# A change to a kernel

A Trainium2 kernel in raw Bass. Each change is traced through the code before it is run; then its result is given, and at the end why.

## The inputs

From the reference program:

~~~python
kernel_name = 'mk_xattn_ffn_d1_seqx_r4_22b2cf'
~~~

The reference program's inputs, by name, type and shape:

~~~text
x: float32 [16, 256, 256]
ctx_1024: float32 [16, 120, 256]
L0_xattn_Wq: float32 [256, 256]
L0_xattn_bq: float32 [256]
L0_xattn_Wk: float32 [256, 256]
L0_xattn_bk: float32 [256]
L0_xattn_Wv: float32 [256, 256]
L0_xattn_bv: float32 [256]
L0_ffn_Wr: float32 [8, 256]
L0_ffn_br: float32 [8]
L0_ffn_W1: float32 [8, 1024, 256]
L0_ffn_b1: float32 [8, 1024]
L0_ffn_W2: float32 [8, 256, 1024]
L0_ffn_b2: float32 [8, 256]
L0_ffn_ln_w: float32 [256]
L0_ffn_ln_b: float32 [256]
~~~

## The kernel

This version passes the check below. Parts that the changes do not touch are left out, as marked.

~~~python
from contextlib import ExitStack
import concourse.bass as bass
from concourse import mybir
F32 = mybir.dt.float32
F16 = mybir.dt.float16
BF16 = mybir.dt.bfloat16
I32 = mybir.dt.int32
U32 = mybir.dt.uint32
ALU = mybir.AluOpType
ACT = mybir.ActivationFunctionType
AX = mybir.AxisListType
P = 128
EPS_LN = 1e-5
EPS_FFN = 1e-12
W_SCALE = 64.0
def at_least(eng, sem, n):
    if not (isinstance(n, int) and n <= 0):
        eng.wait_ge(sem, n)
def alone(eng, sem, n, tally):
    if not (isinstance(n, int) and n <= 0):
        eng.wait_ge(sem, n)
        eng.sem_inc(tally, 1)
def build(nc, x, ctx_in, Wq, bq, Wk, bk, Wv, bv, Wr, br, W1, b1, W2, b2, ln_w, ln_b, out):
    NB, SQ, D = x.shape
    SK = ctx_in.shape[1]
    E, FF, _ = W1.shape
    KD = D // P
    KF = FF // P
    TJ = SQ // P
    NT = NB * TJ
    TOK = NB * SQ
    TOPK = 2
    TB = 2
    BT = TB * P
    BLOCKS = TOPK * TOK // BT + E - 1
    PER_EXPERT = TOK // BT
    TABLE = E * PER_EXPERT + E
    UNITS = TABLE * TB
    SCALE = float(D) ** -0.5
    assert KD == 2 and TJ == 2 and NB == 2 * E and BLOCKS % 2 == 1 and SK <= P
    slot_table = nc.dram_tensor("slot_table", (UNITS * P, 2), I32).ap()
    tokens_dram = nc.dram_tensor("tokens_dram", (TOK, D), F32).ap()
    expert_rows = nc.dram_tensor("expert_rows", (TOPK * TOK + UNITS * P, D), F32).ap()
# ... lines 44 to 52 left out
    with ExitStack() as stack:
        def sb(name, shape, dt=F32):
            return stack.enter_context(nc.sbuf_tensor(name, shape, dt))
        def sem(name):
            return stack.enter_context(nc.semaphore(name))
        def sem2(name):
            return [sem(f"{name}{i}") for i in range(2)]
        WE = KF * D
        w1hi = sb("w1hi", [P, E * WE], F16)
# ... lines 62 to 67 left out
        before = sb("before", [P, P], BF16)
# ... lines 69 to 71 left out
        minus_half = sb("minus_half", [P, 2, TJ])
        ids = sb("ids", [P, NT * TOPK, 2], I32)
        mt = sb("mt", [P, KD, D])
        wv_ext = sb("wv_ext", [P, KD, D + 1])
# ... lines 76 to 80 left out
        b1t = sb("b1t", [P, E * KF])
        stage = [sb(f"stage{i}", [P, KF * D]) for i in range(2)]
        late_lo = w2lo[:, (E - 2) * WE:].bitcast(F32)
        late_hi = w2hi[:, (E - 2) * WE:].bitcast(F32)
# ... lines 85 to 90 left out
        PADS = -(-UNITS // P)
        pad_rows = [late_hi[:, 1024 + 2 * P * i:1024 + 2 * P * (i + 1)].bitcast(I32).rearrange("p (q c) -> p q c", c=2)
                    for i in range(PADS)]
        ctx_sb = [sb(f"ctx_sb{i}", [P, D]) for i in range(2)]
# ... lines 95 to 102 left out
        xnt = sb("xnt", [P, KD, SQ])
        work = sb("work", [P, KD * SQ + 2 * KD * SK + 2 * D + 2 * SK + TJ * SK + TJ * P])
        cut = [0]
        def piece(rows, cols):
            cut[0] += cols
            return work[0:rows, cut[0] - cols:cut[0]]
        xn2t = piece(P, KD * SQ).rearrange("p (k q) -> p k q", k=KD)
        ctxt = piece(P, KD * SK).rearrange("p (k s) -> p k s", k=KD)
# ... lines 111 to 113 left out
        top = sb("top", [P, TJ])
        neg = sb("neg", [P, TJ])
        probs = piece(P, TJ * SK).rearrange("p (j s) -> p j s", j=TJ)
        psum_p = sb("psum_p", [P, TJ])
        rinv = sb("rinv", [P, TJ])
        pt = piece(SK, TJ * P).rearrange("p (j q) -> p j q", j=TJ)
        lg = sb("lg", [P, TJ, E])
        mx = sb("mx", [P, TJ, E])
        ix = sb("ix", [P, TJ, E], U32)
        ixf = sb("ixf", [P, TJ, TOPK])
        oh = sb("oh", [P, TJ, TOPK, E])
        chosen = sb("chosen", [P, TJ, E], BF16)
        seen = sb("seen", [P, E], BF16)
        slot_e = sb("slot_e", [P, TJ, E])
        prod = sb("prod", [P, TJ, TOPK, E])
        slotf = sb("slotf", [P, TJ * TOPK])
        slots = [sb(f"slots{i}", [P, TJ * TOPK], I32) for i in range(2)]
        rows_now = [sb(f"rows_now{i}", [P, TJ * TOPK, 2], I32) for i in range(2)]
        vals = sb("vals", [P, NB, TJ, TOPK])
        gate = sb("gate", [P, NB, TJ, TOPK])
        gexp = stage[0][:, 900:900 + NT]
        gsum = stage[0][:, 950:950 + NT]
        jota = sb("jota", [P, BLOCKS])
        passed = stage[0][:, 0:BLOCKS * E].rearrange("p (t e) -> p t e", e=E)
        skipped = stage[0][:, 1024:1024 + BLOCKS * E].rearrange("p (t e) -> p t e", e=E)
        endb = [stage[0][:, 320 + E * i:320 + E * (i + 1)] for i in range(4)]
        cnt, nblk_i = (stage[0][:, 400 + E * i:400 + E * (i + 1)].bitcast(I32) for i in range(2))
        nblk = stage[0][:, 400 + 2 * E:400 + 3 * E]
        eidf = stage[0][:, 600:600 + BLOCKS]
        firstf = stage[0][:, 700:700 + BLOCKS]
        rowf = stage[0][:, 800:800 + BLOCKS]
        eid = sb("eid", [P, BLOCKS], I32)
        woff = sb("woff", [1, BLOCKS], I32)
        row = sb("row", [1, BLOCKS], I32)
        idx_all = work[:, E * D:E * D + 2 * TB * BLOCKS].bitcast(I32).rearrange("p (t j c) -> p t j c", j=TB, c=2)
        gidx = [sb(f"gidx{i}", [P, TB], I32) for i in range(2)]
        sidx = [sb(f"sidx{i}", [P, TB], I32) for i in range(2)]
        b1s = [sb(f"b1s{i}", [P, KF]) for i in range(2)]
        b2_bc = work[:, 0:E * D]
        lnw_bc, lnb_bc = ctx_sb[0], ctx_sb[1]
        lnb_parts = ctx_sb[1][0:3, 0:D // 2].bitcast(BF16)
        lnb_split = [stage[1][0:3, D * i:D * i + D // 2].bitcast(BF16) for i in range(3)]
        lnb_rest = [stage[1][0:3, D * i:D * (i + 1)] for i in range(3, 7)]
        xg, y_sb = xn, xn2
        xparts = xnt[:, :, :].rearrange("p k q -> p (k q)").bitcast(F16).rearrange("p (i k q) -> p i k q", i=2, k=KD)
        xhi, xlo = xparts[:, 0, :, :], xparts[:, 1, :, :]
        h32 = stage[0][:, :]
        hhi = stage[1][:, 0:KF * P].bitcast(F16)
        hlo = stage[1][:, KF * P:2 * KF * P].bitcast(F16)
        def by_batch(t):
            return t[:, :].bitcast(F32).rearrange("p (b j d) -> p b j d", b=NB, j=TJ)
        first, second = by_batch(w1hi), by_batch(w2lo)
        w1lo_f = w1lo[:, :].bitcast(F32).rearrange("p (n d) -> p n d", d=D)
# ... lines 167 to 174 left out
        bank = [stack.enter_context(nc.psum_tensor(f"bank{i}", [P, 512], F32)) for i in range(8)]
# ... lines 176 to 189 left out
        HB = len(f_h)
# ... lines 191 to 260 left out
        out_mm = sem("out_mm")
        stats3 = sem("stats3")
        rn3_ready = sem("rn3_ready")
        zn_ready = sem("zn_ready")
        zw_ready = sem("zw_ready")
        o_ready = sem("o_ready")
        stored = sem2("stored")
        norm_self = sem("norm_self")
        tally_dve = sem("tally_dve")
        tally_pool = sem("tally_pool")
        stats_self = sem("stats_self")
        max_self = sem("max_self")
        top_self = sem("top_self")
        slot_self = sem("slot_self")
        z_self = sem("z_self")
        block = stack.enter_context(nc.Block())
        N_SMALL = 6
        PEEL = 8
        GROUPS = 3
        LATE = 4
        ROUTED = 64
        def group_of(t, project, i):
            if project is not None and i < GROUPS:
                m, p = project
                return GROUPS * (2 * m + p) + i, (i + p) % 2, p, p, m, i
            if isinstance(t, int) and NB < t <= NB + LATE:
                r = t - NB - 1
                return GROUPS * NB + 4 * r + i, i % 2, r % 2, r // 2, 4 * (r % 2) + i, GROUPS
            return None
        def steps(eng, step, last):
            def one(m, u):
                back = []
                for d in range(6):
                    t = 2 * m + u
                    inside = not isinstance(t, int) or 0 <= t - d < NB
                    back.append((m - (d + 1 - u) // 2, (u + d) % 2) if inside else None)
                step(2 * m + u, u, *back)
            for t in range(PEEL):
                one(t // 2, t % 2)
            with eng.Fori(PEEL // 2, NB // 2) as m:
                one(m, 0)
                one(m, 1)
            for t in range(NB, NB + last):
                one(t // 2, t % 2)
        @block.sync
        def _(sp):
            def load_rows_in(m, p):
                b = 2 * m + p
                at_least(sp, x_loaded[p], 16 * m)
                sp.dma_start(x1[:, bass.ds(b, 1), :, :].rearrange("p a j d -> p (a j) d"), x_v[:, bass.ds(b, 1), :, :].rearrange("p a j d -> p (a j) d")).then_inc(x_loaded[p], 16)
                at_least(sp, ctxt_mm, b - 1)
                sp.dma_start(ctx_sb[p][0:SK, :], ctx_v[:, bass.ds(b, 1), :].rearrange("p a d -> p (a d)")).then_inc(ctx_loaded[p], 16)
            def load_weights(m, p):
                b = 2 * m + p
                at_least(sp, w_mm, GROUPS * (b - 1))
                if p:
                    dst = stage[1][:, :].rearrange("p (k f) -> p k f", k=KD)[:, :, 0:GROUPS * 2 * P]
                    src = w2_v[:, bass.ds(m, 1), :, 0:GROUPS * 2 * P]
                else:
                    dst = stage[0][:, 0:GROUPS * 2 * D].rearrange("p (c d) -> p c d", d=D)
                    src = w1_v[:, bass.ds(m, 1), 0:GROUPS * 2, :]
                sp.dma_start(dst, src.rearrange("p a c d -> p (a c) d")).then_inc(w_loaded[p], 16)
            def load_late(r):
                sp.wait_ge(w_mm, GROUPS * (NB - 1) if r == 0 else GROUPS * NB + 4 * (r - 1))
                e = slice(4 * (r % 2), 4 * (r % 2) + 4)
                if r < 2:
                    dst = stage[r % 2][:, :].rearrange("p (e c d) -> p e c d", e=4, d=D)
                    src = w1_v[:, e, GROUPS * 2:, :]
                else:
                    dst = stage[r % 2][:, :].rearrange("p (e k f) -> p e k f", e=4, k=KD)
                    src = w2_v[:, e, :, GROUPS * 2 * P:]
                for a in range(4):
                    ins = sp.dma_start(dst[:, a], src[:, a]).then_inc(w_loaded[r % 2], 16)
            for w, src in enumerate((Wq, Wk, Wv)):
                sp.dma_start(wqkv[:, w, :, :], src.rearrange("(k p) d -> p k d", p=P)).then_inc(proj_w_loaded, 16)
            with nc.allow_non_contiguous_dma(reason="two short bias columns"):
                sp.dma_start(bqk[:, 0, :], bq.rearrange("(k p) -> p k", p=P)).then_inc(small_loaded, 16)
                sp.dma_start(bqk[:, 1, :], bk.rearrange("(k p) -> p k", p=P)).then_inc(small_loaded, 16)
            sp.dma_start(wr_in, Wr).then_inc(small_loaded, 16)
            sp.dma_start(b1_in, b1.rearrange("e (c p) -> (e c) p", p=P)).then_inc(small_loaded, 16)
            sp.dma_start(bv_bc[:, :], bv.partition_broadcast(P)).then_inc(small_loaded, 16)
            sp.dma_start(br_bc[:, :], br.partition_broadcast(P)).then_inc(small_loaded, 16)
            load_rows_in(0, 0)
            load_weights(0, 0)
            load_rows_in(0, 1)
            sp.wait_ge(consts_pool, 1)
            for i in range(PADS):
                n = min(P, UNITS - i * P)
                sp.dma_start(table_v[i * P:i * P + n, :], pad_rows[i][0:n].rearrange("p q c -> p (q c)")).then_inc(table_blank, 16)
            load_weights(0, 1)
            def step(t, u, measure, project, attend, renorm, route, publish):
                ahead = measure is not None and not (isinstance(t, int) and t < 2)
                if ahead:
                    load_rows_in(*measure)
                if isinstance(t, int) and NB <= t < NB + LATE:
                    load_late(t - NB)
                if route is not None:
                    mr, pr = route
                    r = 2 * mr + pr
                    sp.wait_ge(xn2_ready, r + 1)
                    sp.dma_start(tok_v[:, bass.ds(r, 1), :, :].rearrange("p a j d -> p (a j) d"), xn2[pr][:, :, :]).then_inc(xn2_stored[pr], 16)
                if ahead:
                    load_weights(*measure)
            steps(sp, step, 4)
            sp.wait_ge(ctxt_mm, NB)
            sp.dma_start(lnb_bc[:, :], ln_b.partition_broadcast(P)).then_inc(shift_loaded, 16)
            for p in range(2):
                sp.wait_ge(published[p], ROUTED * NB // 2)
            sp.wait_ge(blocks_ready, 1)
            def load_rows(m, p):
                j = 2 * m + p
                at_least(sp, idx_loaded[p], 16 * m)
                r = sp.value_load(row[0:1, bass.ds(j, 1)], min_val=0, max_val=TABLE - 1)
                sp.dma_start(idx_all[:, bass.ds(j, 1), :, :].rearrange("p a j c -> p (a j c)"),
                             slot_table[bass.ds(r * BT, BT), :].rearrange("(p j) c -> p (j c)", j=TB)).then_inc(idx_loaded[p], 16)
            for p in range(2):
                load_rows(0, p)
            sp.dma_start(b2_bc, b2.rearrange("e d -> (e d)").partition_broadcast(P)).then_inc(late_loaded, 16)
            sp.dma_start(lnw_bc[:, :], ln_w.partition_broadcast(P)).then_inc(late_loaded, 16)
            with sp.Fori(1, BLOCKS // 2) as m:
                load_rows(m, 0)
                load_rows(m, 1)
            load_rows(BLOCKS // 2, 0)
            sp.wait_ge(y_mm, HB * BLOCKS)
            sp.wait_ge(scattered[0], 16 * TB * (BLOCKS // 2 + 1))
            sp.wait_ge(scattered[1], 16 * TB * (BLOCKS // 2))
            def load_pair(m, p):
                at_least(sp, rows_loaded[p], 32 * m)
                for dst, src in ((first, first_v), (second, second_v)):
                    sp.dma_start(dst[:, bass.ds(2 * m + p, 1), :, :].rearrange("p a j d -> p (a j) d"),
                                 src[:, bass.ds(2 * m + p, 1), :, :].rearrange("p a j d -> p (a j) d")).then_inc(rows_loaded[p], 16)
# ... lines 392 to 400 left out
        def _(pool):
# ... lines 402 to 417 left out
            nc.gpsimd.iota(slot0[:, :], [[TOK, E]], base=0, channel_multiplier=0, allow_small_or_imprecise_dtypes=True)
            nc.gpsimd.iota(jota[:, :], [[1, BLOCKS]], base=0, channel_multiplier=0, allow_small_or_imprecise_dtypes=True)
            nc.gpsimd.iota(ids[:, :, 0], [[P, NT], [0, TOPK]], base=0, channel_multiplier=1)
            nc.gpsimd.iota(ids[:, :, 1], [[P, NT], [TOK, TOPK]], base=0, channel_multiplier=1).then_inc(consts_pool, 1)
            tick = [1]
            def then_self(ins):
                tick[0] += 1
                ins.then_inc(pool_self, 1)
                pool.wait_ge(pool_self, tick[0])
            def norm(count, mean, var, nmu, ve, half, scale, shift, eps, ready):
                nc.gpsimd.tensor_scalar(nmu, mean, -1.0, None, ALU.mult)
                nc.gpsimd.tensor_scalar(ve, var, eps, None, ALU.add).then_inc(norm_self, 1)
                pool.wait_ge(norm_self, 2 * count + 1)
                nc.gpsimd.tensor_tensor(scale, ve, half, ALU.pow).then_inc(norm_self, 1)
                pool.wait_ge(norm_self, 2 * count + 2)
                nc.gpsimd.tensor_tensor(shift, nmu, scale, ALU.mult).then_inc(ready, 1)
            def step(t, u, measure, project, attend, renorm, route, publish):
                if measure is not None or renorm is not None:
                    w = slice(0 if measure is not None else 1, 2 if renorm is not None else 1)
                    at_least(pool, xn_ready, min(t - 1, NB) if isinstance(t, int) else t - 1)
                    at_least(pool, xn2_ready, t - 4)
                    alone(pool, stats_ready, t + 1, tally_pool)
# ... lines 440 to 446 left out
                if publish is not None:
                    m, p = publish
                    b = 2 * m + p
                    n = TJ * TOPK
                    if isinstance(b, int) and b == 0:
                        pool.wait_ge(table_blank, 16 * PADS)
                    at_least(pool, published[p], ROUTED * m)
# ... lines 454 to 475 left out
            def give(m, p):
                j = 2 * m + p
                at_least(pool, scattered[p], 16 * TB * m)
                nc.gpsimd.tensor_copy(sidx[p][:, :], idx_all[:, bass.ds(j, 1), :, 1].rearrange("p a j -> p (a j)")).then_inc(sidx_ready, 1)
                pool.wait_ge(sidx_ready, j + 1)
                alone(pool, y_ready, j + 1, tally_pool)
                for t in range(TB):
                    nc.gpsimd.indirect_dma_start(
                        out=expert_rows, out_offset=bass.IndirectOffsetOnAxis(ap=sidx[p][:, t:t + 1], axis=0),
                        in_=y_sb[p][:, t, :], in_offset=None).then_inc(scattered[p], 16)
# ... lines 486 to 494 left out
            give(0, 1)
            with pool.Fori(1, BLOCKS // 2 - 1) as m:
                fetch(m + 1, 1)
                give(m, 0)
                fetch(m + 2, 0)
                give(m, 1)
            m = BLOCKS // 2 - 1
            give(m, 0)
            give(m, 1)
            give(m + 1, 0)
            def finish(m, p):
                b = 2 * m + p
                at_least(pool, zn_ready, b - 1)
                alone(pool, rn3_ready, b, tally_pool)
                alone(pool, stats3, b + 1, tally_pool)
                norm(NB + 3 + b, mv3[p][:, :, 0], mv3[p][:, :, 1], nmu[0][:, 0, :], ve[0][:, 0, :], minus_half[:, 0, :],
                     rn3[p][:, 0, :], rn3[p][:, 1, :], EPS_FFN, rn3_ready)
            def affine(m, p):
                b = 2 * m + p
                pool.wait_ge(zn_ready, b + 1)
                at_least(pool, o_ready, b - 1)
                nc.gpsimd.tensor_tensor(zw_sb[p], zn_sb[p], lnw_bc[:, :].unsqueeze(1).to_broadcast([P, TJ, D]),
                                        ALU.mult).then_inc(zw_ready, 1)
# ... lines 518 to 531 left out
        def _(pe):
# ... lines 533 to 545 left out
            for c in range(KD):
                nc.tensor.transpose(bank[4][:, c * E:(c + 1) * E], wr_in[:, c * P:(c + 1) * P], ident[0:E, 0:E])
            nc.tensor.transpose(bank[4][:, 64:64 + E * KF], b1_in, ident[0:E * KF, 0:E * KF]).then_inc(setup_mm, 1)
            pe.wait_ge(bq_spread, 1)
            for c in range(KD):
                for k in range(KD):
                    nc.tensor.matmul(bank[5][:, c:c + 1], wk[:, k, c * P:(c + 1) * P], bqk[:, 0, k:k + 1],
                                     start=(k == 0), stop=(k == KD - 1))
            for c in range(KD):
                for k in range(KD):
                    nc.tensor.matmul(bank[5][:, 2 + c:3 + c], wq[:, k, c * P:(c + 1) * P], bqk[:, 1, k:k + 1],
                                     start=(k == 0), stop=(k == KD - 1))
            for k in range(KD):
                ins = nc.tensor.matmul(bank[5][:, 4:5], bq_rep[:, k, :], bqk[:, 1, k:k + 1],
                                       start=(k == 0), stop=(k == KD - 1))
            ins.then_inc(setup_mm, 2)
            pe.wait_ge(setup_ev, 5)
            def transpose_group(t, project, i):
                if group_of(t, project, i) is None:
                    return
                n, w, p, second_w, e, g = group_of(t, project, i)
                if i == 0:
                    pe.wait_ge(w_loaded[p], 16 * (e + 1) if project is not None else 16 * (E + 4 * (second_w + 1)))
                at_least(pe, wlo_ready, n - 1)
                for q in range(4):
                    c, k = q // 2, q % 2
                    if project is not None:
                        c += 2 * g
                        col = k * FF + c * P if second_w else c * D + k * P
                    else:
                        col = i * 4 * P + (k * 2 * P + c * P if second_w else c * D + k * P)
                    ins = nc.tensor.transpose(b_w[w][:, q * P:(q + 1) * P], stage[p][:, col:col + P], ident[:, :])
                ins.then_inc(w_mm, 1)
            def turned(out, src, count):
                for k in range(KD):
                    for j in range(TJ):
                        ins = nc.tensor.transpose(out[:, k, j * P:(j + 1) * P], src[:, j, k * P:(k + 1) * P], ident[:, :])
                ins.then_inc(count, 1)
            def step(t, u, measure, project, attend, renorm, route, publish):
                if attend is not None:
                    ma, pa = attend
                    a = 2 * ma + pa
                    pe.wait_ge(xnt_ready, a + 1)
                    pe.wait_ge(kt_ready, a + 1)
                    pe.wait_ge(v_ready, a + 1)
                    at_least(pe, pt_ready, a)
                    for j in range(TJ):
                        for k in range(KD):
                            nc.tensor.matmul(b_s[:, j, :], xnt[:, k, j * P:(j + 1) * P], kt[:, k, :],
                                             start=(k == 0), stop=False)
                        ins = nc.tensor.matmul(b_s[:, j, :], ones[0:SK, :], s_diag[pa], start=False, stop=True)
# ... lines 597 to 606 left out
                if route is not None:
                    mr, pr = route
                    r = 2 * mr + pr
                    pe.wait_ge(xn2_ready, r + 1)
                    pe.wait_ge(xnt_ready, min(t - 1, NB) if isinstance(t, int) else t - 1)
                    turned(b_x, xn2[pr], x2t_mm)
                if publish is not None:
# ... lines 614 to 644 left out
                if route is not None:
                    pe.wait_ge(xn2t_ready, r + 1)
                    at_least(pe, slot_self, 5 * r - 4)
                    for j in range(TJ):
                        for k in range(KD):
                            ins = nc.tensor.matmul(b_lg[:, j, :], xn2t[:, k, j * P:(j + 1) * P], wrt[:, k, :],
                                                   start=(k == 0), stop=(k == KD - 1))
                    ins.then_inc(lg_mm, 1)
                if attend is not None:
                    pe.wait_ge(pt_ready, a + 1)
                    at_least(pe, x1_ready, a)
                    for j in range(TJ):
                        ins = nc.tensor.matmul(b_o[:, j, :], pt[:, j, :], v_sb[pa], start=True, stop=True)
                    ins.then_inc(o_mm, 1)
                transpose_group(t, project, 2)
                transpose_group(t, project, 3)
            steps(pe, step, 5)
            pe.wait_ge(seen_ready, NB)
            pe.wait_ge(slots_ready, NB)
            nc.tensor.matmul(bank[5][:, 0:E], ones_bf[:, :], seen[:, :], start=True, stop=True).then_inc(count_mm, 1)
            pe.wait_ge(xn2t_ready, NB)
            pe.wait_ge(wlo_ready, GROUPS * NB + 4 * LATE)
            pe.wait_ge(blocks_ready, 1)
            def turn(m, p):
                j = 2 * m + p
                pe.wait_ge(gathered[p], 16 * TB * (m + 1))
                at_least(pe, xlo_ready, j)
                for k in range(KD):
                    for t in range(TB):
                        ins = nc.tensor.transpose(f_x[:, k, t * P:(t + 1) * P], xg[p][:, t, k * P:(k + 1) * P], ident[:, :])
                ins.then_inc(xg_mm, 1)
            def weights_at(m, p):
                return pe.value_load(woff[0:1, bass.ds(2 * m + p, 1)], min_val=0, max_val=(E - 1) * WE)
            def up(m, p, at, after):
                j = 2 * m + p
                pe.wait_ge(xlo_ready, j + 1)
                for c in range(KF):
                    q = c // 2
                    dst = f_h[q][:, (c % 2) * BT:(c % 2 + 1) * BT]
                    if c % 2 == 0:
                        at_least(pe, gelu_ready, HB * (j - 1) + q + 1)
                    if c == KF - 3:
                        later = weights_at(*after)
                    for k in range(KD):
                        col = bass.ds(at + (c * D + k * P), P)
                        nc.tensor.matmul(dst, w1hi[:, col], xhi[:, k, :], start=(k == 0), stop=False)
                        nc.tensor.matmul(dst, w1hi[:, col], xlo[:, k, :], start=False, stop=False)
                        ins = nc.tensor.matmul(dst, w1lo[:, col], xhi[:, k, :], start=False, stop=(k == KD - 1))
                    if c % 2 == 1:
                        ins.then_inc(h_mm, 1)
                return later
            def down(m, p, at, after=None, turned=None):
                j = 2 * m + p
                later = None
                at_least(pe, y_ready, j)
                for c in range(KF):
                    if c == KF // 2 and turned is not None:
                        turn(*turned)
                    if c % 2 == 0:
                        pe.wait_ge(split_ready, HB * j + c // 2 + 1)
                    if c == KF - 3 and after is not None:
                        later = weights_at(*after)
                    col = bass.ds(at + c * D, D)
                    for t in range(TB):
                        h = slice(c * BT + t * P, c * BT + (t + 1) * P)
                        nc.tensor.matmul(f_y[t], hhi[:, h], w2hi[:, col], start=(c == 0), stop=False)
                        nc.tensor.matmul(f_y[t], hhi[:, h], w2lo[:, col], start=False, stop=False)
                        ins = nc.tensor.matmul(f_y[t], hlo[:, h], w2hi[:, col], start=False, stop=(c == KF - 1))
                    if c % 2 == 1:
                        ins.then_inc(y_mm, 1)
                return later
            def pair(m):
                at = up(m, 1, weights_at(m, 1), (m, 0))
                at = down(m, 0, at, (m + 1, 0), turned=(m + 1, 0))
                at = up(m + 1, 0, at, (m, 1))
                down(m, 1, at, turned=(m + 1, 1))
            LAST = BLOCKS // 2 - 1
# ... lines 722 to 731 left out
            down(LAST + 1, 0, weights_at(LAST + 1, 0))
            pe.wait_ge(gelu_ready, HB * BLOCKS)
            pe.wait_ge(shift_split, 1)
            def sum_up(m, p):
                b = 2 * m + p
                at_least(pe, o_ready, b - 1)
                for j in range(TJ):
                    nc.tensor.matmul(b_out[p][:, j, :], ident[:, :], x1[:, bass.ds(b, 1), j, :].rearrange("p a d -> p (a d)"),
                                     start=True, stop=False)
                    ins = nc.tensor.matmul(b_out[p][:, j, :], ones_bf[0:3, :], lnb_parts, start=False, stop=True)
                ins.then_inc(out_mm, 1)
# ... lines 743 to 748 left out
        def _(act):
            act.wait_ge(setup_mm, 2)
            for c in range(KD):
                nc.scalar.copy(mt[:, c, :], bank[c][:, 0:D])
                ins = nc.scalar.copy(wv_ext[:, c, 0:D], bank[2 + c][:, 0:D])
            ins.then_inc(setup_ev, 1)
            act.wait_ge(setup_mm, 3)
            nc.scalar.copy(wrt[:, :, :], bank[4][:, 0:KD * E].rearrange("p (k e) -> p k e", k=KD))
            nc.scalar.copy(b1t[:, :], bank[4][:, 64:64 + E * KF]).then_inc(setup_ev, 1)
            act.wait_ge(setup_mm, 5)
            nc.scalar.copy(wv_ext[:, :, D], bank[5][:, 0:2])
            nc.scalar.copy(g_col[:, :], bank[5][:, 2:4])
            nc.scalar.copy(c_col[:, :], bank[5][:, 4:5]).then_inc(setup_ev, 1)
            act.wait_ge(setup_ev, 3)
            nc.scalar.activation(ident_c[:, :], ident[:, :], ACT.Identity, scale=c_col[:, 0:1]).then_inc(setup_ev, 2)
            act.wait_ge(setup_ev, 5)
            act.wait_ge(table_blank, 16 * PADS)
            def high_part(t, project, i):
                if group_of(t, project, i) is None:
                    return
                n, w, p, second_w, e, g = group_of(t, project, i)
                act.wait_ge(w_mm, n + 1)
                dst = w2hi if second_w else w1hi
                nc.scalar.activation(dst[:, bass.ds(e * WE + g * 512, 512)], b_w[w], ACT.Copy,
                                     scale=W_SCALE).then_inc(whi_ready, 1)
            def normalised(out, batch, u, which, done):
                for j in range(TJ):
                    ins = nc.scalar.activation(out[:, j, :], x1[:, bass.ds(batch, 1), j, :].rearrange("p a d -> p (a d)"),
                                               ACT.Identity, bias=rn[u][:, which, 1, j:j + 1], scale=rn[u][:, which, 0, j:j + 1])
                ins.then_inc(done, 1)
            def step(t, u, measure, project, attend, renorm, route, publish):
                if project is not None:
                    m, p = project
                    b = 2 * m + p
                    act.wait_ge(ctxt_mm, b + 1)
                    nc.scalar.copy(ctxt[:, :, :], b_ctxt).then_inc(ctxt_ready, 1)
                if route is not None:
                    mr, pr = route
                    r = 2 * mr + pr
                    act.wait_ge(x2t_mm, r + 1)
                    at_least(act, lg_mm, r)
                    nc.scalar.copy(xn2t[:, :, :], b_x).then_inc(xn2t_ready, 1)
                if attend is not None:
# ... lines 792 to 797 left out
                    ins.then_inc(exp_ready, 1)
                high_part(t, project, 0)
                if project is not None:
                    act.wait_ge(xt_mm, b + 1)
# ... lines 802 to 806 left out
                    ins.then_inc(kt_ready, 1)
                if attend is not None:
                    act.wait_ge(pt_mm, a + 1)
                    nc.scalar.copy(pt[:, :, :], b_pt).then_inc(pt_ready, 1)
                high_part(t, project, 1)
                if measure is not None:
                    mn, pn = measure
                    act.wait_ge(rn_ready, t + 1)
                    at_least(act, xt_mm, t - 1)
                    normalised(xn[pn], 2 * mn + pn, u, 0, xn_ready)
                high_part(t, project, 2)
                if renorm is not None:
                    ms, ps = renorm
                    n = 2 * ms + ps
                    act.wait_ge(rn_ready, t + 1)
                    at_least(act, x2t_mm, n - 1)
                    at_least(act, xn2_stored[ps], 16 * ms)
                    normalised(xn2[ps], n, u, 1, xn2_ready)
                high_part(t, project, 3)
            steps(act, step, 5)
            act.wait_ge(gate_diff, 1)
            nc.scalar.activation(gexp, gexp, ACT.Exp).then_inc(gate_exp, 1)
            nc.scalar.activation(c_col[:, :], c_col[:, :], ACT.Gelu)
            def x_high(m, p):
                j = 2 * m + p
                act.wait_ge(xg_mm, j + 1)
                at_least(act, h_mm, HB * j)
                nc.scalar.copy(xhi, f_x).then_inc(xhi_ready, 1)
            def gelu(m, p, q):
                j = 2 * m + p
                act.wait_ge(h_mm, HB * j + q + 1)
                if q == 0:
                    act.wait_ge(b1_staged, j + 1)
                at_least(act, split_ready, HB * (j - 1) + q + 1)
                for c in (2 * q, 2 * q + 1):
                    ins = nc.scalar.activation(h32[:, c * BT:(c + 1) * BT], f_h[q][:, (c % 2) * BT:(c % 2 + 1) * BT],
                                               ACT.Gelu, bias=b1s[p][:, c:c + 1], scale=1.0 / W_SCALE)
                ins.then_inc(gelu_ready, 1)
            def ahead(m1, p1, m2, p2):
                for q in range(HB):
                    gelu(m1, p1, q)
                x_high(m2, p2)
            x_high(0, 0)
            ahead(0, 0, 0, 1)
            ahead(0, 1, 1, 0)
            ahead(1, 0, 1, 1)
            with act.Fori(1, BLOCKS // 2 - 1) as m:
                ahead(m, 1, m + 1, 0)
                ahead(m + 1, 0, m + 1, 1)
            m = BLOCKS // 2 - 1
            ahead(m, 1, m + 1, 0)
            for q in range(HB):
                gelu(m + 1, 0, q)
            act.wait_ge(h_mm, HB * BLOCKS)
            act.wait_ge(rn2_kept, NB)
            def again(m, p):
                b = 2 * m + p
                at_least(act, z_ready, b - 1)
                for j in range(TJ):
                    ins = nc.scalar.activation(xf_sb[p][:, j, :], x1[:, bass.ds(b, 1), j, :].rearrange("p a d -> p (a d)"), ACT.Identity,
                                               bias=rn2[:, bass.ds(b, 1), 1, j], scale=rn2[:, bass.ds(b, 1), 0, j])
                ins.then_inc(xf_ready, 1)
            def normal(m, p):
                b = 2 * m + p
                act.wait_ge(rn3_ready, b + 1)
                at_least(act, zw_ready, b - 1)
                for j in range(TJ):
                    ins = nc.scalar.activation(zn_sb[p][:, j, :], z_sb[p][:, j, :], ACT.Identity,
                                               bias=rn3[p][:, 1, j:j + 1], scale=rn3[p][:, 0, j:j + 1])
                ins.then_inc(zn_ready, 1)
            def store(m, p):
                b = 2 * m + p
                act.wait_ge(o_ready, b + 1)
                act.dma_start(out_v[:, bass.ds(b, 1), :, :].rearrange("p a j d -> p (a j) d"), o_sb[p]).then_inc(stored[p], 16)
# ... lines 881 to 891 left out
                    normal(m, p)
                    store(m - 1, p)
            m = NB // 2 - 1
            for p in range(2):
                normal(m, p)
                store(m - 1, p)
            for p in range(2):
                store(m, p)
        @block.vector
        def _(dve):
            tick = [0]
            def chain(ins):
                tick[0] += 1
                ins.then_inc(dve_self, 1)
                dve.wait_ge(dve_self, tick[0])
            dve.wait_ge(small_loaded, 16 * N_SMALL)
            nc.vector.tensor_copy(bq_rep, bqk[:, 0, :].unsqueeze(2).to_broadcast([P, KD, P])).then_inc(bq_spread, 1)
            def low_part(t, project, i):
                if group_of(t, project, i) is None:
                    return
                n, w, p, second_w, e, g = group_of(t, project, i)
                dve.wait_ge(whi_ready, n + 1)
                hi, lo = (w2hi, w2lo) if second_w else (w1hi, w1lo)
                col = bass.ds(e * WE + g * 512, 512)
                nc.vector.scalar_tensor_tensor(out=lo[:, col], in0=b_w[w], scalar=W_SCALE, in1=hi[:, col],
                                               op0=ALU.mult, op1=ALU.subtract).then_inc(wlo_ready, 1)
            def rows_of(batch, j):
                return x1[:, bass.ds(batch, 1), j, :].rearrange("p a d -> p (a d)")
            def step(t, u, measure, project, attend, renorm, route, publish):
                m, p = project or (0, 0)
                ma, pa = attend or (0, 0)
                mr, pr = route or (0, 0)
                mk, pk = publish or (0, 0)
                b, a, r, k = 2 * m + p, 2 * ma + pa, 2 * mr + pr, 2 * mk + pk
                if attend is not None:
                    dve.wait_ge(s_mm, a + 1)
                    nc.vector.tensor_reduce(top[:, :], b_s, AX.X, ALU.max).then_inc(max_self, 1)
                if attend is not None:
                    dve.wait_ge(max_self, 2 * a + 1)
                    nc.vector.tensor_scalar(neg[:, :], top[:, :], -SCALE, None, ALU.mult).then_inc(max_ready, 1)
                measured = [(w, 2 * z[0] + z[1]) for w, z in enumerate((measure, renorm)) if z is not None]
# ... lines 933 to 947 left out
                if publish is not None:
                    dve.wait_ge(slot_self, 5 * k + 2)
                    nc.vector.tensor_tensor(seen[:, :], seen[:, :], chosen[:, 1, :], ALU.add).then_inc(seen_ready, 1)
                    for j in range(TJ):
                        ins = nc.vector.tensor_tensor(prod[:, j, :, :], oh[:, j, :, :],
                                                      slot_e[:, j, :].unsqueeze(1).to_broadcast([P, TOPK, E]), ALU.mult)
                        ins.then_inc(slot_self, 1)
# ... lines 955 to 960 left out
                if publish is not None:
                    dve.wait_ge(slot_self, 5 * k + 4)
                    nc.vector.tensor_reduce(slotf[:, :], prod[:, :, :, :].rearrange("p j k e -> p (j k) e"), AX.X, ALU.add).then_inc(slot_self, 1)
                low_part(t, project, 0)
                if publish is not None:
                    at_least(dve, published[pk], ROUTED * mk)
                    dve.wait_ge(slot_self, 5 * k + 5)
                    nc.vector.tensor_copy(slots[pk][:, :], slotf[:, :]).then_inc(slots_ready, 1)
                if project is not None:
                    dve.wait_ge(v_mm, b + 1)
                    if isinstance(b, int) and b == 0:
                        dve.wait_ge(setup_ev, 5)
                    nc.vector.tensor_tensor(v_sb[p], b_v[:, 0:D], bv_bc[0:SK, :], ALU.add)
# ... lines 974 to 978 left out
                if route is not None:
                    dve.wait_ge(lg_mm, r + 1)
                    nc.vector.tensor_tensor(lg[:, :, :], b_lg, br_bc[:, :].unsqueeze(1).to_broadcast([P, TJ, E]), ALU.add).then_inc(top_self, 1)
                low_part(t, project, 1)
                if route is not None:
                    alone(dve, top_self, 5 * r + 1, tally_dve)
# ... lines 985 to 994 left out
                if route is not None:
# ... lines 996 to 1001 left out
                    nc.vector.tensor_copy(ixf[:, :, :], ix[:, :, 0:TOPK]).then_inc(top_self, 1)
                low_part(t, project, 2)
                if route is not None:
                    dve.wait_ge(top_self, 5 * r + 4)
                    nc.vector.tensor_tensor(oh[:, :, :, :].rearrange("p j k e -> p (j k) e"),
                                            iota8[:, :].unsqueeze(1).to_broadcast([P, TJ * TOPK, E]),
                                            ixf[:, :, :].rearrange("p j k -> p (j k)").unsqueeze(2).to_broadcast([P, TJ * TOPK, E]),
                                            ALU.is_equal).then_inc(top_self, 1)
                if route is not None:
                    dve.wait_ge(top_self, 5 * r + 5)
                    nc.vector.tensor_tensor(chosen[:, :, :], oh[:, :, 0, :], oh[:, :, 1, :], ALU.add).then_inc(chosen_ready, 1)
                low_part(t, project, 3)
            steps(dve, step, 5)
            dve.wait_ge(count_mm, 1)
            chain(nc.vector.tensor_scalar(cnt, bank[5][:, 0:E], float(BT - 1), None, ALU.add))
            chain(nc.vector.tensor_scalar(nblk_i, cnt, BT.bit_length() - 1, None, ALU.arith_shift_right))
            chain(nc.vector.tensor_copy(nblk, nblk_i))
            chain(nc.vector.tensor_copy(endb[0], nblk))
            for s, d in enumerate((1, 2, 4)):
                nc.vector.tensor_copy(endb[s + 1][:, 0:d], endb[s][:, 0:d])
                chain(nc.vector.tensor_tensor(endb[s + 1][:, d:E], endb[s][:, d:E], endb[s][:, 0:E - d], ALU.add))
            ends = endb[3].unsqueeze(1).to_broadcast([P, BLOCKS, E])
            chain(nc.vector.tensor_tensor(passed, ends, jota[:, :].unsqueeze(2).to_broadcast([P, BLOCKS, E]), ALU.is_le))
            nc.vector.tensor_reduce(eidf, passed[:, :, 0:E - 1], AX.X, ALU.add)
            chain(nc.vector.tensor_tensor(skipped[:, :, 0:E - 1], passed[:, :, 0:E - 1],
                                          nblk[:, 0:E - 1].unsqueeze(1).to_broadcast([P, BLOCKS, E - 1]), ALU.mult))
            nc.vector.tensor_copy(eid[:, :], eidf)
            nc.vector.tensor_scalar(woff[:, :], eidf[0:1, :], float(WE), None, ALU.mult)
            chain(nc.vector.tensor_reduce(firstf, skipped[:, :, 0:E - 1], AX.X, ALU.add))
            chain(nc.vector.scalar_tensor_tensor(out=rowf, in0=eidf, scalar=float(PER_EXPERT), in1=jota[:, :],
                                                 op0=ALU.mult, op1=ALU.add))
            chain(nc.vector.tensor_tensor(firstf, rowf, firstf, ALU.subtract))
            nc.vector.tensor_copy(row[:, :], firstf[0:1, :]).then_inc(blocks_ready, 1)
            v2 = vals[:, :, :, :].rearrange("p b j k -> p (b j) k")
            g2 = gate[:, :, :, :].rearrange("p b j k -> p (b j) k")
            nc.vector.tensor_tensor(gexp, v2[:, :, 1], v2[:, :, 0], ALU.subtract).then_inc(gate_diff, 1)
            dve.wait_ge(gate_exp, 1)
            chain(nc.vector.tensor_scalar(gsum, gexp, 1.0, None, ALU.add))
            chain(nc.vector.reciprocal(g2[:, :, 0], gsum))
            nc.vector.tensor_tensor(g2[:, :, 1], gexp, g2[:, :, 0], ALU.mult)
            dve.wait_ge(shift_loaded, 16)
            left = lnb_bc[0:3, :]
            for i in range(3):
                chain(nc.vector.tensor_copy(lnb_split[i], left))
                if i < 2:
                    chain(nc.vector.tensor_tensor(lnb_rest[i], left, lnb_split[i], ALU.subtract))
                    left = lnb_rest[i]
            chain(nc.vector.tensor_scalar(lnb_rest[2], lnb_split[0], ident[0:3, 0:1], None, ALU.mult))
            chain(nc.vector.scalar_tensor_tensor(out=lnb_rest[3], in0=lnb_split[1], scalar=ident[0:3, 1:2], in1=lnb_rest[2],
                                                 op0=ALU.mult, op1=ALU.add))
            nc.vector.scalar_tensor_tensor(out=lnb_parts, in0=lnb_split[2], scalar=ident[0:3, 2:3], in1=lnb_rest[3],
                                           op0=ALU.mult, op1=ALU.add).then_inc(shift_split, 1)
            def x_low(m, p):
                j = 2 * m + p
                dve.wait_ge(xhi_ready, j + 1)
                nc.vector.tensor_tensor(xlo, f_x, xhi, ALU.subtract).then_inc(xlo_ready, 1)
            def split(m, p, parts=range(HB)):
                j = 2 * m + p
                for q in parts:
                    s = slice(q * 2 * BT, (q + 1) * 2 * BT)
                    dve.wait_ge(gelu_ready, HB * j + q + 1)
                    at_least(dve, y_mm, HB * (j - 1) + q + 1)
                    nc.vector.tensor_copy(hhi[:, s], h32[:, s]).then_inc(hhi_ready, 1)
                    dve.wait_ge(hhi_ready, HB * j + q + 1)
                    nc.vector.tensor_tensor(hlo[:, s], h32[:, s], hhi[:, s], ALU.subtract).then_inc(split_ready, 1)
            def y_out(m, p):
                j = 2 * m + p
                e = dve.value_load(eid[0:1, bass.ds(j, 1)], min_val=0, max_val=E - 1)
                dve.wait_ge(y_mm, HB * (j + 1))
                at_least(dve, scattered[p], 16 * TB * m)
                for t in range(TB):
                    ins = nc.vector.scalar_tensor_tensor(out=y_sb[p][:, t, :], in0=f_y[t], scalar=1.0 / W_SCALE,
                                                         in1=b2_bc[:, bass.ds(e * D, D)], op0=ALU.mult, op1=ALU.add)
                ins.then_inc(y_ready, 1)
            def ahead(m1, p1, m2, p2):
                split(m1, p1, range(HB // 2))
                x_low(m2, p2)
                split(m1, p1, range(HB // 2, HB))
# ... lines 1080 to 1086 left out
            y_out(0, 1)
            with dve.Fori(1, BLOCKS // 2 - 1) as m:
                ahead(m, 1, m + 1, 0)
                y_out(m, 0)
                ahead(m + 1, 0, m + 1, 1)
                y_out(m, 1)
            m = BLOCKS // 2 - 1
            ahead(m, 1, m + 1, 0)
            y_out(m, 0)
# ... lines 1096 to 1116 left out
            def measure_z(m, p):
                alone(dve, z_ready, 2 * m + p + 1, tally_dve)
                for j in range(TJ):
                    ins = nc.vector.bn_aggr(mv3[p][:, j, :], st3[p][:, j, :])
                ins.then_inc(stats3, 1)
            def finish(m, p):
                b = 2 * m + p
                dve.wait_ge(zw_ready, b + 1)
                dve.wait_ge(out_mm, b + 1)
                at_least(dve, stored[p], 16 * m)
                nc.vector.tensor_tensor(o_sb[p], b_out[p], zw_sb[p], ALU.add).then_inc(o_ready, 1)
# ... lines 1128 to 1140 left out
_INS = ['x', 'ctx_1024', 'L0_xattn_Wq', 'L0_xattn_bq', 'L0_xattn_Wk', 'L0_xattn_bk', 'L0_xattn_Wv', 'L0_xattn_bv',
        'L0_ffn_Wr', 'L0_ffn_br', 'L0_ffn_W1', 'L0_ffn_b1', 'L0_ffn_W2', 'L0_ffn_b2', 'L0_ffn_ln_w', 'L0_ffn_ln_b']
_OUTS = [((16, 256, 256), 'float32')]
def kernel(**inputs):
# ... lines 1145 to 1150 left out
    for name in _INS:
        a = _np.ascontiguousarray(inputs[name])
        arrays[f"in_{name}_dram"] = a
        args.append(nc.dram_tensor(f"in_{name}_dram", a.shape, _mybir.dt.from_np(a.dtype), kind="ExternalInput").ap())
    for i, (shape, dtype) in enumerate(_OUTS):
        dt = _mybir.dt.from_np(_np.dtype(dtype))
        args.append(nc.dram_tensor(f"out_{i}_dram", shape, dt, kind="ExternalOutput").ap())
    build(nc, *args)
    r = _run(nc, [arrays], core_ids=[0])
    got = tuple(r.results[0][f"out_{i}_dram"] for i in range(len(_OUTS)))
    return got[0]
~~~

## The check

Each version is built for the chip and then run in the instruction-level simulator with its race detector on. The run must end, and the outputs must be finite and agree with the reference within bounds. A version can fail by a data race, a semaphore race, a deadlock, NaN or inf, wrong values, a read of memory that it has not written, or a refusal by the build. The simulator fills memory that was never written with NaN and refuses most reads of bytes that still belong to an earlier tile.

## Change 1, to the kernel above

~~~diff
--- before.py
+++ after.py
@@ -131,17 +131,17 @@
         rows_now = [sb(f"rows_now{i}", [P, TJ * TOPK, 2], I32) for i in range(2)]
         vals = sb("vals", [P, NB, TJ, TOPK])
         gate = sb("gate", [P, NB, TJ, TOPK])
-        gexp = stage[0][:, 900:900 + NT]
-        gsum = stage[0][:, 950:950 + NT]
+        gexp = prod[:, :, :, :].rearrange("p j k e -> p (j k e)")[:, 0:NT]
+        gsum = oh[:, :, :, :].rearrange("p j k e -> p (j k e)")[:, 0:NT]
         jota = sb("jota", [P, BLOCKS])
-        passed = stage[0][:, 0:BLOCKS * E].rearrange("p (t e) -> p t e", e=E)
-        skipped = stage[0][:, 1024:1024 + BLOCKS * E].rearrange("p (t e) -> p t e", e=E)
-        endb = [stage[0][:, 320 + E * i:320 + E * (i + 1)] for i in range(4)]
-        cnt, nblk_i = (stage[0][:, 400 + E * i:400 + E * (i + 1)].bitcast(I32) for i in range(2))
-        nblk = stage[0][:, 400 + 2 * E:400 + 3 * E]
-        eidf = stage[0][:, 600:600 + BLOCKS]
-        firstf = stage[0][:, 700:700 + BLOCKS]
-        rowf = stage[0][:, 800:800 + BLOCKS]
+        passed = work[:, 0:BLOCKS * E].rearrange("p (t e) -> p t e", e=E)
+        skipped = work[:, 1024:1024 + BLOCKS * E].rearrange("p (t e) -> p t e", e=E)
+        endb = [work[:, 320 + E * i:320 + E * (i + 1)] for i in range(4)]
+        cnt, nblk_i = (work[:, 400 + E * i:400 + E * (i + 1)].bitcast(I32) for i in range(2))
+        nblk = work[:, 400 + 2 * E:400 + 3 * E]
+        eidf = work[:, 600:600 + BLOCKS]
+        firstf = work[:, 700:700 + BLOCKS]
+        rowf = work[:, 800:800 + BLOCKS]
         eid = sb("eid", [P, BLOCKS], I32)
         woff = sb("woff", [1, BLOCKS], I32)
         row = sb("row", [1, BLOCKS], I32)
@@ -278,15 +278,25 @@
         PEEL = 8
         GROUPS = 3
         LATE = 4
+        SLOT = 2
         ROUTED = 64
         def group_of(t, project, i):
             if project is not None and i < GROUPS:
                 m, p = project
-                return GROUPS * (2 * m + p) + i, (i + p) % 2, p, p, m, i
-            if isinstance(t, int) and NB < t <= NB + LATE:
-                r = t - NB - 1
-                return GROUPS * NB + 4 * r + i, i % 2, r % 2, r // 2, 4 * (r % 2) + i, GROUPS
-            return None
+                return GROUPS * (2 * m + p) + i, (i + p) % 2, p, p, m, i, i == 0
+            if not isinstance(t, int) or t <= NB:
+                return None
+            if t > NB + 4:
+                r = t - NB - 4
+            elif i == SLOT:
+                r, i = 0, t - NB - 1
+            else:
+                return None
+            return GROUPS * NB + 4 * r + i, i % 2, r % 2, r // 2, 4 * (r % 2) + i, GROUPS, i == 0
+        def late_groups(do):
+            for r in range(1, LATE):
+                for i in range(4):
+                    do(NB + 4 + r, None, i)
         def steps(eng, step, last):
             def one(m, u):
                 back = []
@@ -352,7 +362,7 @@
                 ahead = measure is not None and not (isinstance(t, int) and t < 2)
                 if ahead:
                     load_rows_in(*measure)
-                if isinstance(t, int) and NB <= t < NB + LATE:
+                if isinstance(t, int) and NB <= t < NB + 2:
                     load_late(t - NB)
                 if route is not None:
                     mr, pr = route
@@ -362,6 +372,8 @@
                 if ahead:
                     load_weights(*measure)
             steps(sp, step, 4)
+            for r in range(2, LATE):
+                load_late(r)
             sp.wait_ge(ctxt_mm, NB)
             sp.dma_start(lnb_bc[:, :], ln_b.partition_broadcast(P)).then_inc(shift_loaded, 16)
             for p in range(2):
@@ -563,8 +575,8 @@
             def transpose_group(t, project, i):
                 if group_of(t, project, i) is None:
                     return
-                n, w, p, second_w, e, g = group_of(t, project, i)
-                if i == 0:
+                n, w, p, second_w, e, g, starts = group_of(t, project, i)
+                if starts:
                     pe.wait_ge(w_loaded[p], 16 * (e + 1) if project is not None else 16 * (E + 4 * (second_w + 1)))
                 at_least(pe, wlo_ready, n - 1)
                 for q in range(4):
@@ -573,7 +585,7 @@
                         c += 2 * g
                         col = k * FF + c * P if second_w else c * D + k * P
                     else:
-                        col = i * 4 * P + (k * 2 * P + c * P if second_w else c * D + k * P)
+                        col = (e % 4) * 4 * P + (k * 2 * P + c * P if second_w else c * D + k * P)
                     ins = nc.tensor.transpose(b_w[w][:, q * P:(q + 1) * P], stage[p][:, col:col + P], ident[:, :])
                 ins.then_inc(w_mm, 1)
             def turned(out, src, count):
@@ -662,6 +674,7 @@
             pe.wait_ge(seen_ready, NB)
             pe.wait_ge(slots_ready, NB)
             nc.tensor.matmul(bank[5][:, 0:E], ones_bf[:, :], seen[:, :], start=True, stop=True).then_inc(count_mm, 1)
+            late_groups(transpose_group)
             pe.wait_ge(xn2t_ready, NB)
             pe.wait_ge(wlo_ready, GROUPS * NB + 4 * LATE)
             pe.wait_ge(blocks_ready, 1)
@@ -766,7 +779,7 @@
             def high_part(t, project, i):
                 if group_of(t, project, i) is None:
                     return
-                n, w, p, second_w, e, g = group_of(t, project, i)
+                n, w, p, second_w, e, g, starts = group_of(t, project, i)
                 act.wait_ge(w_mm, n + 1)
                 dst = w2hi if second_w else w1hi
                 nc.scalar.activation(dst[:, bass.ds(e * WE + g * 512, 512)], b_w[w], ACT.Copy,
@@ -824,9 +837,14 @@
                     normalised(xn2[ps], n, u, 1, xn2_ready)
                 high_part(t, project, 3)
             steps(act, step, 5)
+            for i in range(4):
+                high_part(NB + 5, None, i)
             act.wait_ge(gate_diff, 1)
             nc.scalar.activation(gexp, gexp, ACT.Exp).then_inc(gate_exp, 1)
             nc.scalar.activation(c_col[:, :], c_col[:, :], ACT.Gelu)
+            for r in range(2, LATE):
+                for i in range(4):
+                    high_part(NB + 4 + r, None, i)
             def x_high(m, p):
                 j = 2 * m + p
                 act.wait_ge(xg_mm, j + 1)
@@ -909,7 +927,7 @@
             def low_part(t, project, i):
                 if group_of(t, project, i) is None:
                     return
-                n, w, p, second_w, e, g = group_of(t, project, i)
+                n, w, p, second_w, e, g, starts = group_of(t, project, i)
                 dve.wait_ge(whi_ready, n + 1)
                 hi, lo = (w2hi, w2lo) if second_w else (w1hi, w1lo)
                 col = bass.ds(e * WE + g * 512, 512)
@@ -1039,6 +1057,7 @@
             chain(nc.vector.tensor_scalar(gsum, gexp, 1.0, None, ALU.add))
             chain(nc.vector.reciprocal(g2[:, :, 0], gsum))
             nc.vector.tensor_tensor(g2[:, :, 1], gexp, g2[:, :, 0], ALU.mult)
+            late_groups(low_part)
             dve.wait_ge(shift_loaded, 16)
             left = lnb_bc[0:3, :]
             for i in range(3):
~~~

### Trace

1. The diff, in order.
   - `gexp`, `gsum` move from `stage[0]` to the first NT columns of `prod` and `oh`.
   - `passed`, `skipped`, `endb`, `cnt`, `nblk_i`, `nblk`, `eidf`, `firstf`, `rowf` move from `stage[0]` to `work`, same columns.
   - `SLOT = 2` is new. `group_of` returns a seventh value, spreads late round 0 over steps NB+1 to NB+4, and maps rounds 1 to 3 to t = NB+5 to NB+7. `late_groups` walks those three rounds.
   - Sync: `load_late` for t = NB, NB+1 in the steps; rounds 2 and 3 after them.
   - PE: `starts` gates the `w_loaded` wait; the column becomes `(e % 4) * 4 * P`; `late_groups(transpose_group)` follows the count matmul.
   - ACT: the unpacking changes; round 1 of `high_part` goes before `gate_diff`, rounds 2 and 3 after the Exp and Gelu.
   - DVE: the unpacking changes; `late_groups(low_part)` goes after the gate arithmetic and before `shift_loaded`.

2. Constants. The output shape gives NB = 16, D = 256, SQ = 256. `NB == 2 * E` gives E = 8. TJ = 2, NT = 32, TOK = 4096, BT = 256, BLOCKS = 32 + 7 = 39. Four groups of 512 columns per expert (`g * 512`, g up to 3) give WE = 2048, so KF = 8.

3. Do the small scratch views fit? `prod` and `oh` hold TJ * TOPK * E = 32 fp32 columns, exactly NT. In `work`, `passed` is 0 to 312, `endb` 320 to 352, `cnt`, `nblk_i`, `nblk` 400 to 424, `eidf` 600 to 639, `firstf` 700 to 739, `rowf` 800 to 839, `skipped` 1024 to 1336. None overlap. `work` must already hold `idx_all` up to 2048 + 156 = 2204.

4. Are old readers of `prod` and `oh` finished when `gexp` and `gsum` are written? The last `slotf` reduce reads `prod` and raises `slot_self` to 5k + 5, which DVE awaits before the `slots` copy. `oh` is read by the `prod` multiplies, which DVE awaits through `5 * k + 4`, and by the `chosen` add of an earlier step. ACT rewrites `gexp` only after `gate_diff`, and DVE reads it after `gate_exp`. The printed accesses are ordered.

5. Are readers of the `work` pieces finished before DVE writes `cnt` and `passed`? DVE first waits `count_mm`. PE issues that matmul after its `xn2t`, `ctxt` and `pt` reads, and the Trainium skill's tensor-engine page says matmuls complete in program order. ACT's writes of those pieces were awaited by PE. Afterwards, sync overwrites `work` with `b2_bc` and `idx_all` only after `blocks_ready`, raised by the `row` copy that reads `firstf`; the reads of `eidf` lie behind a later `chain` wait. This closes.

6. Could a late transpose now collide with DVE's read of `bank[5]`? The lines defining `b_w` are left out. In the version that passes, DVE raises `slots_ready` to 16 in step 20 before low parts 1, 2 and 3 of that step, and PE may then write `bank[5]`. Low parts 2 and 3 read `b_w[0]` and `b_w[1]` after that. If either were `bank[5]`, that version would race. So `b_w` lies elsewhere.

7. Group numbers. t = 17, 18, 19, 20 at i = 2 give r = 0 and n = 48, 49, 50, 51 with e = 0, 1, 2, 3; `starts` is true at t = 17. Then t = 21 gives r = 1, n = 52 to 55, p = 1; t = 22 gives 56 to 59; t = 23 gives 60 to 63. All 16 groups appear once, so the final `wlo_ready` of 48 + 16 = 64 agrees in number. For late groups `(e % 4)` equals the new i, so the columns match.

8. Loads. `load_late(0)` waits `w_mm` 45, `load_late(1)` 48, `load_late(2)` 52 and `load_late(3)` 56. The stage 1 count for round 1 is 16 * (8 + 4) = 192, and 8 + 4 DMAs on `w_loaded[1]` supply it. Rounds 0 and 1 therefore receive their data.

9. State when the steps end. Low parts for n = 0 to 51 ran, so `wlo_ready` = 52; likewise `whi_ready` = 52 and `w_mm` = 52. PE runs the count matmul and enters round 1:
   - n = 52: `at_least(pe, wlo_ready, n - 1)` asks 51, met; `w_mm` becomes 53.
   - n = 53: asks 52, met; `w_mm` becomes 54.
   - n = 54: asks 53. This needs `low_part` of n = 52.

10. Where does DVE issue `low_part` of n = 52? The DVE stretch from `steps(dve, step, 5)` to `dve.wait_ge(shift_loaded, 16)` is printed whole. It computes the block table, raises `gate_diff`, executes `dve.wait_ge(gate_exp, 1)`, forms `g2`, and only then calls `late_groups(low_part)`. No other printed line raises `wlo_ready`.

11. Who raises `gate_exp`? ACT, by the Exp that follows `act.wait_ge(gate_diff, 1)`. Before that, the new loop runs `high_part(NB + 5, None, i)` for i = 0 to 3, n = 52 to 55, each with `act.wait_ge(w_mm, n + 1)`:
   - n = 52 asks 53, met.
   - n = 53 asks 54, met; `whi_ready` becomes 54.
   - n = 54 asks 55. `w_mm` stands at 54, as PE has not issued that transpose.

12. The circle: ACT waits for `w_mm` 55, which PE raises after `wlo_ready` 53; DVE raises that after `gate_exp` 1; ACT raises that after its four high parts. Could a queue slip past a wait? Each wait stands in the program of its own engine before the instruction in question, and no other engine supplies any of the three increments. Two PSUM buffers allow PE to lead the low parts by two groups, and ACT's loop requires a lead of four. The stop occurs on every schedule.

13. Remaining places. Sync sits at `load_late(3)`, asking `w_mm` 56, so `shift_loaded` never arrives either; that is a consequence. The `lnb_split` writes to `stage[1]` lie behind `whi_ready` 64, ordered after the transposes that read it. Block-phase PSUM use stays behind `wlo_ready` 64 on PE.

14. Weighing. The scratch moves are ordered by `count_mm`, `blocks_ready` and `slot_self`, and nothing printed races before the stop. The three-engine cycle is certain and falls just after the steps. The forecast is a deadlock: PE at `wlo_ready` 53, ACT at `w_mm` 55, DVE at `gate_exp` 1.

Verdict before the run: it deadlocks (chance of passing: 2 in 100).

### Result

The version deadlocked.

~~~text
DeadlockException: Deadlock detected!
simulate(): machine quiescent with 46 timeline(s) still parked — deadlock:
  core 0 I-2152: parked on SemWait { wait: SyncWait { sync_type: semaphore, id: 152, ant_name: Some("wlo_ready"), wait_mode: sem_ge_imm, wait_value: Some(53), wait_reg: None }, receive_overhead_ns: 29 }
  core 0 I-222: parked on SemWait { wait: SyncWait { sync_type: semaphore, id: 150, ant_name: Some("w_mm"), wait_mode: sem_ge_imm, wait_value: Some(56), wait_reg: None }, receive_overhead_ns: 0 }
  core 0 I-5016: parked on SemWait { wait: SyncWait { sync_type: semaphore, id: 150, ant_name: Some("w_mm"), wait_mode: sem_ge_imm, wait_value: Some(55), wait_reg: None }, receive_overhead_ns: 8 }
[cut]
~~~

## Trying a fix

Steps 9 to 12 found this: the message parks `wlo_ready` at 53 (PE), `w_mm` at 55 (ACT) and 56 (sync's `load_late(3)`). DVE's `gate_exp` wait is beyond the cut. At most two high parts may precede the Exp; the other two must follow it.

~~~diff
--- before.py
+++ after.py
@@ -838,9 +838,11 @@
                 high_part(t, project, 3)
             steps(act, step, 5)
-            for i in range(4):
+            for i in range(2):
                 high_part(NB + 5, None, i)
             act.wait_ge(gate_diff, 1)
             nc.scalar.activation(gexp, gexp, ACT.Exp).then_inc(gate_exp, 1)
             nc.scalar.activation(c_col[:, :], c_col[:, :], ACT.Gelu)
+            for i in range(2, 4):
+                high_part(NB + 5, None, i)
             for r in range(2, LATE):
                 for i in range(4):
~~~

ACT's first two waits ask `w_mm` 53 and 54, which PE supplies with `wlo_ready` at 52. The Exp then releases DVE, whose low parts free PE for 55 onwards. All 16 late groups keep their order, so `whi_ready` and `wlo_ready` still end at 64. The stage reloads wait for 52 and 56. The remaining risk is a race in a left-out line, hidden by the stop, over `work`, `prod`, `oh` or the unprinted PSUM views. Chance of passing: 87 in 100.

The patched version passed the check.

The patched version passed in the simulator and was not run on a chip. The patch cures the cycle and gives up only the placement of the high parts of groups 54 and 55 ahead of the wait for `gate_diff`. The cause's "the other two must follow it" holds only while DVE stays as changed: round 1's low parts could instead go between `gate_diff` and `dve.wait_ge(gate_exp, 1)`, leaving all four high parts in front. No run tested that.

## Why change 1 failed

The rule is that a wait hangs when its only supplier stands, through other waits, behind the waiting instruction. The circle here comes from program order on each engine and from the two-group lead that `at_least(pe, wlo_ready, n - 1)` allows. In the original kernel all late groups ended inside the steps, ahead of the gate exchange.

A chip would hang too (not run): the waits are in the program, and the Trainium skill's page on debugging hangs names unsatisfiable semaphore waits as a cause.

The trace in hindsight. The forecast was right. Step 12 decided it, from the counts in steps 9 to 11, and these steps hold; the message also bears out step 13 on sync. Step 5 rested partly on left-out pieces of `work`, and step 6 on an inference about the left-out `b_w`. The failing run stops before the late rounds end, but the patched version keeps both placements, so its clean run settles those doubts for the simulator.

To carry over. When double-buffered work is moved past a handshake between two of its engines, count how many groups one engine must finish before the handshake while the other frees none. Here the limit was two, `wlo_ready` n - 1, and the loop demanded four.
